# A change to a kernel

A Trainium2 kernel in raw Bass. Each change is traced through the code before it is run; then its result is given, and at the end why.

## The inputs

From the reference program:

~~~python
kernel_name = 'mk_seq_postln_d1_jaxref_r8_218c4b'
~~~

The reference program's inputs, by name, type and shape:

~~~text
L0_attn_x: float32 [16, 256, 128]
L0_attn_ln0_w: float32 [128]
L0_attn_ln0_b: float32 [128]
L0_attn_ln1_w: float32 [128]
L0_attn_ln1_b: float32 [128]
L0_attn_ln2_w: float32 [128]
L0_attn_ln2_b: float32 [128]
L0_attn_time_decay: float32 [128]
L0_attn_time_first: float32 [128]
L0_attn_tmk: float32 [128]
L0_attn_tmv: float32 [128]
L0_attn_tmr: float32 [128]
L0_attn_Wk: float32 [128, 128]
L0_attn_Wv: float32 [128, 128]
L0_attn_Wr: float32 [128, 128]
L0_attn_Wo: float32 [128, 128]
L0_attn_cmk: float32 [128]
L0_attn_cmr: float32 [128]
L0_attn_Wfk: float32 [512, 128]
L0_attn_Wfr: float32 [128, 128]
L0_attn_Wfv: float32 [128, 512]
L0_ffn_Ws1: float32 [128, 512]
L0_ffn_bs1: float32 [512]
L0_ffn_Ws2: float32 [256, 128]
L0_ffn_bs2: float32 [128]
L0_ffn_We1: float32 [12, 128, 768]
L0_ffn_be1: float32 [12, 768]
L0_ffn_We2: float32 [12, 384, 128]
L0_ffn_be2: float32 [12, 128]
L0_ffn_Wr: float32 [128, 12]
L0_ffn_br: float32 [12]
~~~

## The kernel

This version passes the check below. Parts that the changes do not touch are left out, as marked.

~~~python
import concourse.bass as bass
from concourse import mybir
from contextlib import ExitStack
def build(nc, x, out, vecs, rows, sqw, wfk, wfv, wrt, ws1, ws2, we1, we2, be1, be2, bs2):
    F32, BF16 = mybir.dt.float32, mybir.dt.bfloat16
    I32, U32 = mybir.dt.int32, mybir.dt.uint32
    ALU = mybir.AluOpType
    ACT = mybir.ActivationFunctionType
    AX = mybir.AxisListType
    ds = bass.ds
    B, T, C = x.shape
    P = 128
    N = B * T
    NT = N // P
    CT = 4
    CH = NT // CT
    W = CT * P
    SQ = W // T
    E = we1.shape[0]
    HR = we2.shape[1]
    HK = HR // P
    H1 = 2 * HR
    HF = wfk.shape[1] // P
    HS = ws2.shape[0] // P
    K = 2
    SLOTS = K * N
    TILES = (SLOTS + E * (P - 1)) // P
    U = 5
    XB, YO = 2 * U, 2 * U
# ... lines 30 to 33 left out
    UNUSED = TILES - SLOTS // P
    PADS = E + UNUSED
    EX = E + 1
# ... lines 37 to 42 stand in the diff
    unused_v = dispatch[E * REGION:, :].rearrange("(i p) c -> p i c", p=P)
    pad_rows = nc.dram_tensor("pad_rows", (E * P, RW), F32, kind="Internal").ap()
    pad_rows_v = pad_rows.rearrange("(i p) c -> p i c", p=P)
    routed = nc.dram_tensor("routed_rows", (SLOTS + PADS * P, C), F32, kind="Internal").ap()
    routed_v = routed[0:SLOTS, :].rearrange("(k n p t) c -> p k n t c", p=P, k=K, t=CT)
    ctx = ExitStack()
    with ctx:
        def sb(name, shape, dt=F32):
            return ctx.enter_context(nc.sbuf_tensor(name, shape, dt))
# ... lines 52 to 76 left out
        be1_sb = sb("be1_sb", [E, H1])
        ones_row = sb("ones_row", [1, E])
        of_expert = sb("of_expert", [EX, TILES])
        tile_bias = sb("tile_bias", [P, H1 // P, TILES])
# ... lines 81 to 87 left out
        ident = sb("ident", [P, P])
# ... lines 89 to 91 left out
        lane_f = sb("lane_f", [P, P])
# ... lines 93 to 97 left out
        base_tile = sb("base_tile", [P, E])
        run = sb("run", [P, E])
        ntl = sb("ntl", [P, EX])
        low_p = sb("low_p", [P, 1])
        word_c = sb("word_c", [P, 1])
        code_c = sb("code_c", [P, 1])
        code_b = sb("code_b", [EX, P])
        keep_first = sb("keep_first", [P, E])
        keep_i = sb("keep_i", [P, E], I32)
        ones_ex = sb("ones_ex", [P, EX])
# ... lines 108 to 122 left out
        wait_here = sb("wait_here", [1, 1])
        lg = sb("lg", [P, NT, E])
# ... lines 125 to 130 stand in the diff
        z0 = tmp("z0", [P, CT, C])
        z0w = tmp("z0w", [P, CT, C])
# ... lines 133 to 137 left out
        both = {n: tmp(f"both{n}", [P, CT, 2]) for n in "012"}
# ... lines 139 to 160 left out
        kf = tmp("kf", [P, HF, W])
        th2 = tmp("th2", [P, W])
        x2c = tmp("x2c", [P, W])
        s13 = tmp("s13", [P, CT, C])
        x3c = tmp("x3c", [P, CT, C])
# ... lines 166 to 193 stand in the diff
        goes = [sb(f"goes{b}", [P, U, 2]) for b in range(DB)]
# ... lines 195 to 210 left out
        banks = [ctx.enter_context(nc.psum_tensor(f"bank{i}", [P, 512], F32)) for i in range(8)]
        pk, pv, pr, pT, pf0, pf1, pkv, po = banks
        pf = (pf0, pf1)
        s = {}
        for n in ("w_loaded rows_loaded turned_sign mix_w_ready x_loaded consts pool_consts edges scaled "
                  "bn0 bn1 bn2 bn3 pow0 pow1 pow2 pow3 nmr0 nmr1 nmr2 nmr3 "
                  "z0_ready z0w_ready x0_ready z1_ready hT_psum hT_ready k_ready v_ready r_ready "
                  "pp_ready delta_ready gaps_ready exp_ready ev_ready states_ready rec_ready s13_ready y_half nd_ready den_half den_ready th_ready yT_ready "
# ... lines 219 to 229 stand in the diff
            s2[n] = sem("e_" + n)
# ... lines 231 to 233 left out
        y_loaded = [sem(f"y_loaded{m}") for m in range(CH)]
        stored = sem("stored")
        LAST_B = len(BATCH) - 1
# ... lines 237 to 243 stand in the diff
            return pkv if j and c >= EARLY else pv
        fin = [banks[c][:, :].rearrange("p (n c) -> p n c", c=C) for c in range(CH)]
# ... lines 246 to 248 left out
        def attention_sync(sp):
# ... lines 250 to 259 left out
            sp.wait_ge(s["pads_built"], 1)
            for to, lo, hi in ((pad_rows_v, 0, E), (unused_v, E, PADS)):
                sp.dma_start(to[:, :, 0:C], zero_row.unsqueeze(1).to_broadcast([P, hi - lo, C])).then_inc(s["pads_written"], 16)
                sp.dma_start(to[:, :, C:RW], pad_cols[:, lo:hi, :]).then_inc(s["pads_written"], 16)
# ... lines 264 to 277 left out
        def chosen(v, b):
            nv = nc.vector
            lo, hi = BATCH[b][0] * CT, BATCH[b][1] * CT
            m = hi - lo
            def routed_by(ins):
                routed_ops[0] += 1
                ins.then_inc(s["route"], 1)
                v.wait_ge(s["route"], routed_ops[0])
            v.wait_ge(s["logits_ready"], BATCH[b][1])
            for k, of in enumerate((lg[:, lo:hi, :], lg2[:, 0:m, :])):
                found = rows_all[:, lo:hi, CODE] if k == 0 else which[:, 0:m]
                routed_by(nv.tensor_reduce(top[k][:, 0:m], of, AX.X, ALU.max))
                routed_by(nv.tensor_tensor(eq[:, 0:m, :], of, over(top[k][:, 0:m], E), ALU.is_equal))
                routed_by(nv.tensor_tensor(eq[:, 0:m, :], eq[:, 0:m, :], under(keep_first[:, :], m), ALU.mult))
                routed_by(nv.tensor_reduce(found, eq[:, 0:m, :], AX.X, ALU.max))
                routed_by(nv.tensor_tensor(pick[k][:, 0:m, :], under(keep_first[:, :], m), over(found, E), ALU.is_equal))
                if k == 0:
                    routed_by(nv.scalar_tensor_tensor(lg2[:, 0:m, :], pick[0][:, 0:m, :], -1e30, of, ALU.mult, ALU.add))
            nv.tensor_tensor(fall[:, 0:m], top[1][:, 0:m], top[0][:, 0:m], ALU.subtract).then_inc(s["fall_ready"], 1)
            nv.tensor_tensor(sel[:, BT - m:BT, :], pick[0][:, 0:m, :], pick[1][:, 0:m, :], ALU.add).then_inc(s["chosen"], 1)
        def placed(v, b, ps):
            nv = nc.vector
            lo, hi = BATCH[b][0] * CT, BATCH[b][1] * CT
            m = hi - lo
            def routed_by(ins):
                routed_ops[0] += 1
                ins.then_inc(s["route"], 1)
                v.wait_ge(s["route"], routed_ops[0])
            v.wait_ge(s["rel_ready"], b + 1)
            routed_by(nv.tensor_scalar(total[:, 0:m], rel[:, 0:m], 1.0, None, ALU.add))
            routed_by(nv.reciprocal(rows_all[:, lo:hi, W0], total[:, 0:m]))
            routed_by(nv.tensor_tensor(w_second[:, 0:m], rel[:, 0:m], rows_all[:, lo:hi, W0], ALU.mult))
            nv.tensor_tensor(rows_all[:, lo:hi, DW], w_second[:, 0:m], rows_all[:, lo:hi, W0], ALU.subtract)
            v.wait_ge(s["prefix_ready"], b + 1)
            routed_by(nv.tensor_tensor(eq[:, 0:m, :], ps[:, 0:m * E].rearrange("p (n e) -> p n e", e=E), under(run[:, :], m), ALU.add))
            nv.tensor_tensor(run[:, :], run[:, :], ps[:, m * E:(m + 1) * E], ALU.add)
            for k in range(K):
                last = nv.tensor_tensor(pick[k][:, 0:m, :], pick[k][:, 0:m, :], eq[:, 0:m, :], ALU.mult)
            routed_by(last)
            for k in range(K):
                last = nv.tensor_reduce(slot[:, k, 0:m], pick[k][:, 0:m, :], AX.X, ALU.add)
            routed_by(last)
            nv.tensor_copy(slot_i[:, :, lo:hi], slot[:, :, 0:m]).then_inc(s["slots_ready"], 1)
        def fallen(a, b):
            m = (BATCH[b][1] - BATCH[b][0]) * CT
            a.wait_ge(s["fall_ready"], b + 1)
            nc.scalar.activation(rel[:, 0:m], fall[:, 0:m], ACT.Exp, scale=1.0 / TAU).then_inc(s["rel_ready"], 1)
        def prefixes(t, b, ps):
            nt = nc.tensor
            m = (BATCH[b][1] - BATCH[b][0]) * CT
            t.wait_ge(s["chosen"], b + 1)
# ... lines 329 to 334 left out
            last.then_inc(s["prefix_ready"], 1)
        def scatter_rows(g, first, last):
            ng = nc.gpsimd
            for i in range(first, last):
                n, k = i // K, i % K
                for b, (lo, hi) in enumerate(BATCH):
# ... lines 341 to 347 stand in the diff
            nv = nc.vector
# ... lines 349 to 387 left out
            def number_rows():
                v.wait_ge(s["iotas"], 1)
                nv.tensor_copy(pad_cols[:, :, TOKEN - C], pad_i[:, :]).then_inc(s["pads_built"], 1)
# ... lines 391 to 398 left out
                nv.tensor_scalar(code_c[:, :], part_f[:, :], -1.0, float(E), ALU.mult, ALU.add).then_inc(s["scaled"], 1)
                v.wait_ge(s["scaled"], 4)
                nv.scalar_tensor_tensor(word_c[:, :], part_f[:, :], 16.0 * (REGION // P), low_p[:, :], ALU.mult, ALU.add)
                nv.tensor_scalar(code_b[:, :], lane_f[0:EX, :], 0.0, code_c[0:EX, 0:1], ALU.mult, ALU.add).then_inc(s["scaled"], 1)
# ... lines 403 to 424 left out
            def stats3(c):
                after(v, "nmr3", c)
                v.wait_ge(s["x3_ready"], c + 1)
                stats("3", x3c, c)
# ... lines 429 to 437 left out
            def gaps(c):
# ... lines 439 to 442 left out
                nv.scalar_tensor_tensor(by_sequence(gap[:, 1, :]), by_sequence(pk[:, :]), col(FIRST), pp[:, :, 0:T],
                                        ALU.add, ALU.subtract).then_inc(s["delta_ready"], 1)
# ... lines 445 to 451 left out
            def states(c):
                after(v, "nd_ready", c)
                v.wait_ge(s["ev_ready"], c + 1)
                for q in range(SQ):
                    at = slice(q * T, (q + 1) * T)
# ... lines 457 to 460 left out
            def carried(c):
                after(v, "yT_ready", c)
                v.wait_ge(s["states_ready"], c + 1)
                for n in range(2):
                    last = nv.tensor_tensor(by_sequence(nd[:, n, :]), ab[:, n, :, 0:T], by_sequence(old_in_output), ALU.mult)
# ... lines 466 to 484 left out
            def x3(c):
                v.wait_ge(s["th2_ready"], c + 1)
                v.wait_ge(s["kv_ready"], c + 1)
                after(v, "x3_ready", c)
                nv.scalar_tensor_tensor(x2c[:, :], th2[:, :], 1.0, pkv[:, :], ALU.add, ALU.mult).then_inc(s["x2_step"], 1)
                v.wait_ge(s["x2_step"], c + 1)
                v.wait_ge(s["s13_ready"], c + 1)
                after(v, "xn_ready", c)
                nv.scalar_tensor_tensor(x3c[:, :, :].rearrange("p n c -> p (n c)"), x2c[:, :], 0.5,
                                        s13[:, :, :].rearrange("p n c -> p (n c)"),
                                        ALU.mult, ALU.add).then_inc(s["x3_ready"], 1)
            def logits(c):
                v.wait_ge(s["logits_psum"], c + 1)
                nv.tensor_tensor(lg[:, ds(c * CT, CT), :], pT[:, 0:CT * E].rearrange("p (n e) -> p n e", e=E),
                                 br_sb.unsqueeze(1).to_broadcast([P, CT, E]), ALU.add).then_inc(s["logits_ready"], 1)
            done = [0]
            def tiled_by(ins):
                done[0] += 1
                ins.then_inc(s2["tiles_step"], 1)
                v.wait_ge(s2["tiles_step"], done[0])
            def shared_act(c, j):
                v.wait_ge(s2["sh_up"], c * HS + j + 1)
                v.wait_ge(s2["sh_gelu"], c * HS + j + 1)
                if j == 0:
                    after2(v, "sh_out", c)
                nv.scalar_tensor_tensor(ash[:, j, :], up_bank(c, j)[:, :], col(BS1 + j), gsh[:, j, :], ALU.add,
                                        ALU.mult).then_inc(s2["sh_act"], 1)
            def shared_take(c):
                if c == 0:
                    v.wait_ge(s["bias_loaded"], 16)
# ... lines 515 to 555 stand in the diff
            one_over(1); output(1); stats1(4); weigh_v(2); states(2); stats2(1); maximum(3); carried(2); gaps(3)
            stats0(6); x3(0); stats3(0); mix(1); one_over(2); output(2); stats1(5); weigh_v(3); stats0(7)
            stats2(2); states(3); maximum(4); carried(3); gaps(4); x3(1); mix(2); stats3(1); one_over(3)
            logits(0); output(3); weigh_v(4); states(4); stats2(3); carried(4); maximum(5); stats1(6); gaps(5)
            one_over(4); x3(2); mix(3); stats3(2); logits(1); stats1(7); output(4); chosen(v, 0); weigh_v(5)
            stats2(4); states(5); logits(2); maximum(6); carried(5); gaps(6); x3(3); mix(4); stats3(3)
            placed(v, 0, pT[:, PT_PREFIX]); one_over(5); output(5); weigh_v(6); stats2(5)
            states(6); maximum(7); carried(6); gaps(7); x3(4); mix(5); stats3(4); one_over(6); output(6)
# ... lines 564 to 573 stand in the diff
            na = nc.scalar
            def decays():
                a.wait_ge(s["w_loaded"], 5 * 16)
                na.activation(dec[:, 5:6], col(DECAY), ACT.Exp).then_inc(s["consts"], 1)
# ... lines 578 to 620 left out
            def by_channel(c):
                a.wait_ge(s["xnT_psum"], c + 1)
                na.activation(xnT_all[:, ds(c * W, W)], pT[:, :], ACT.Copy).then_inc(s["xnT_ready"], 1)
            def below(c):
# ... lines 625 to 627 left out
                na.activation(below_m[:, :, :], gap[:, :, :], ACT.Relu).then_inc(s["gaps_ready"], 1)
            def factors(c):
# ... lines 630 to 632 left out
                na.activation(e_minus[:, :, :], below_m[:, :, :], ACT.Exp, scale=-1.0).then_inc(s["exp_ready"], 1)
            def x1(c):
# ... lines 635 to 637 left out
                na.activation(x1c[:, :, :], po[:, :].rearrange("p (n c) -> p n c", c=C), ACT.Copy).then_inc(s["x1_ready"], 1)
            def gate(c):
                a.wait_ge(s["r_ready"], c + 1)
                after(a, "y_half", c)
                na.activation(th[:, :], pr[:, :], ACT.Tanh, scale=0.5).then_inc(s["th_ready"], 1)
            def gate2(c):
                a.wait_ge(s["r2_ready"], c + 1)
                after(a, "x2_step", c)
                na.activation(th2[:, :], pr[:, :], ACT.Tanh, scale=0.5).then_inc(s["th2_ready"], 1)
            def relu(c, j):
                a.wait_ge(s["fk_ready"], c * HF + j + 1)
                if j == 0:
                    after(a, "kv_ready", c)
                na.activation(kf[:, j, :], pf[j % 2][:, :], ACT.Relu).then_inc(s["relu_done"], 1)
            def square(c, j):
                a.wait_ge(s["relu_done"], c * HF + j + 1)
                na.activation(kf[:, j, :], kf[:, j, :], ACT.Square).then_inc(s["sq_act"], 1)
            def shared_gelu(c, j):
# ... lines 656 to 665 stand in the diff
            relu(0, 1); gate(2); square(0, 0); relu(0, 2); x1(1); square(0, 2); relu(0, 3); square(0, 1)
            square(0, 3); norm1(4); norm2(1); below(3); affine2(1); affine2k(1); factors(3); gate2(1)
# ... lines 668 to 679 left out
            shared_gelu(0, 0); gate(7); norm3(5); shared_gelu(0, 1); relu(6, 0); relu(6, 1); by_channel(5)
            square(6, 0); relu(6, 2); square(6, 1); relu(6, 3); x1(7); square(6, 2); square(6, 3); norm2(7)
            gate2(6); affine2(7); affine2k(7); shared_gelu(1, 0); fallen(a, 2); relu(7, 0); square(7, 0)
            relu(7, 1); square(7, 1); relu(7, 2); square(7, 2); relu(7, 3); square(7, 3); norm3(6)
            shared_gelu(1, 1); gate2(7); by_channel(6); shared_gelu(2, 0); shared_gelu(2, 1)
# ... lines 685 to 691 stand in the diff
            ng.tensor_tensor(nm[:, :], mv_[:, :, 0], minus4[:, :], ALU.mult).then_inc(step, 1)
# ... lines 693 to 696 left out
        def attention_gpsimd(g):
            ng = nc.gpsimd
            ng.memset(ident[:, :], 0.0).then_inc(s["pool_consts"], 1)
# ... lines 700 to 711 left out
            def deviation(c, n):
                g.wait_ge(s["bn" + n], c * 2 + 2)
                after(g, ("z0_ready", "z1_ready", "z2_ready", "xn_ready")[int(n)], c)
                if n == "3":
                    over_deviation(g, veps[n], negm3, rstd[n], nmr3, mv[n], s["pow" + n], c, s["nmr" + n])
                else:
                    ng.tensor_tensor(veps[n][:, :], mv[n][:, :, 1], eps4[:, :], ALU.add).then_inc(s["pow" + n], 1)
                    g.wait_ge(s["pow" + n], c * 2 + 1)
                    ng.tensor_tensor(rstd[n][:, :], veps[n][:, :], half[:, :], ALU.pow).then_inc(s["pow" + n], 1)
                    g.wait_ge(s["pow" + n], c * 2 + 2)
                    ng.tensor_tensor(both[n][:, :, :], mv[n][:, :, 0:3:2], over(rstd[n][:, :], 2), ALU.mult).then_inc(s["nmr" + n], 1)
# ... lines 723 to 730 left out
            def shift0(c):
                g.wait_ge(s["z0w_ready"], c + 1)
                if c == CH - 1:
                    g.wait_ge(s["pads_written"], 4 * 16)
                ng.tensor_tensor(x0_all[:, ds(c * CT, CT), :], z0w[:, :, :],
                                 ln0b.unsqueeze(1).to_broadcast([P, CT, C]), ALU.add).then_inc(s["x0_ready"], 1)
# ... lines 737 to 748 left out
            deviation(4, "1"); deviation(1, "2"); shift0(5); add_new(2); deviation(0, "3"); residual(1)
            deviation(6, "0"); deviation(5, "1"); deviation(2, "2"); add_new(3); residual(2); deviation(1, "3")
            deviation(7, "0"); weigh0(6); shift0(6); deviation(3, "2"); add_new(4); weigh0(7); deviation(6, "1")
            shift0(7); deviation(2, "3"); deviation(7, "1"); residual(3); deviation(4, "2"); add_new(5)
            residual(4); deviation(3, "3"); scatter_rows(g, 0, 7); deviation(5, "2"); scatter_rows(g, 7, 9)
# ... lines 754 to 761 stand in the diff
            t.wait_ge(s["pool_consts"], 2)
            t.wait_ge(s["edges"], 1)
            def turned(of):
                for n in range(CT):
                    last = nt.transpose(pT[:, n * P:(n + 1) * P], of[:, n, :], ident[:, :])
                return last
            readers = {"pT": None, "pr": None}
# ... lines 769 to 775 stand in the diff
                    t.wait_ge(s["mix_w_ready"], 1)
                o = to[:, :].rearrange("p (q t) -> p q t", t=T)
                nt.matmul(o, mixa[:, n, :], hT[:, :, 1:T + 1], start=True, stop=False)
                nt.matmul(o, mixb[:, n, :], hT[:, :, 0:T], start=False, stop=True).then_inc(s[name], 1)
# ... lines 780 to 799 left out
            def turn3(c):
                t.wait_ge(s["xn_ready"], c + 1)
                take_bank("pT", "xnT_ready", c + 1)
                turned(x_all[:, c * CT:(c + 1) * CT, :]).then_inc(s["xnT_psum"], 1)
            def router(c):
                t.wait_ge(s["xnT_ready"], c + 1)
                take_bank("pT", "logits_ready", c + 1)
                for n in range(CT):
                    last = nt.matmul(pT[:, n * E:(n + 1) * E], xnT_all[:, c * W + n * P:c * W + (n + 1) * P], wrt_sb[:, :],
                                     start=True, stop=True)
                last.then_inc(s["logits_psum"], 1)
# ... lines 811 to 819 left out
            def receptance2(c):
                t.wait_ge(s["h2_ready"], c + 1)
                take_bank("pr", "th2_ready", c + 1)
                for n in range(CT):
                    q, at = n * P // T, n * P % T
# ... lines 825 to 827 left out
            def mixed_channels(c):
                t.wait_ge(s["sq_act"], (c + 1) * HF)
# ... lines 830 to 844 left out
            def bank_read(c, j, of, first, other):
# ... lines 846 to 851 left out
                else:
                    t.wait_ge(*(other if j else first))
            def shared_up(c, j):
                t.wait_ge(s["expert_w_loaded"], 5 * 16)
                bank_read(c, j, "sh_act", (s["delta_ready"], CH), (s["th2_ready"], CH))
                nt.matmul(up_bank(c, j)[:, :], ws1_sb[:, j * P:(j + 1) * P],
                          xnT_all[:, c * W:(c + 1) * W], start=True, stop=True).then_inc(s2["sh_up"], 1)
            def shared_gate(c, j):
                t.wait_ge(s["expert_w_loaded"], 5 * 16)
                bank_read(c, j, "sh_gelu", (s["ev_ready"], CH), (s["x2_step"], CH))
                nt.matmul(gate_bank(c, j)[:, :], ws1_sb[:, (HS + j) * P:(HS + j + 1) * P],
                          xnT_all[:, c * W:(c + 1) * W], start=True, stop=True).then_inc(s2["sh_gate"], 1)
            def shared_back(c):
                if c == 0:
                    t.wait_ge(s["x1_ready"], CH)
                t.wait_ge(s2["sh_act"], (c + 1) * HS)
                if c == 2:
                    t.wait_ge(s["relu_done"], CH * HF)
                after2(t, "sh_taken", max(c - 1, min(c, 1)))
# ... lines 871 to 888 stand in the diff
            rwkv(0); values(2); keys(2); turn2(0); receptance2(0); hidden(0, 0); turn1(3); receptance(2)
            hidden(0, 1); rwkv(1); hidden(0, 2); hidden(0, 3); keys(3); values(3); mixed_channels(0); turn2(1)
            receptance2(1); hidden(1, 0); hidden(1, 1); hidden(1, 2); receptance(3); turn3(0); rwkv(2); turn1(4)
            hidden(1, 3); keys(4); mixed_channels(1); turn2(2); values(4); receptance2(2); router(0)
            hidden(2, 0); receptance(4); hidden(2, 1); hidden(2, 2); hidden(2, 3); turn1(5); rwkv(3); turn3(1)
            keys(5); values(5); mixed_channels(2); turn2(3); receptance2(3); router(1); hidden(3, 0)
            receptance(5); hidden(3, 1); turn1(6); rwkv(4); hidden(3, 2); hidden(3, 3); turn3(2); keys(6)
            router(2); mixed_channels(3); turn2(4); values(6); prefix(0); hidden(4, 0); receptance2(4)
            hidden(4, 1); receptance(6); hidden(4, 2); turn3(3); rwkv(5); turn1(7); hidden(4, 3); keys(7)
            mixed_channels(4); turn2(5); values(7); router(3); hidden(5, 0); hidden(5, 1); shared_up(0, 0)
            hidden(5, 2); hidden(5, 3); rwkv(6); turn3(4); receptance2(5); router(4); mixed_channels(5)
            turn2(6); receptance(7); shared_gate(0, 0); prefix(1); hidden(6, 0); hidden(6, 1); shared_gate(0, 1)
# ... lines 901 to 919 stand in the diff
                return sp.value_load(word[0:1, n:n + 1])
            def owner_in(at):
                return sp.snap(at & 15).with_bounds(min_val=0, max_val=E - 1)
            def load_rows(n, at):
                row = sp.snap((at >> 4) * P).with_bounds(min_val=0, max_val=E * REGION + (UNUSED - 1) * P)
                if n >= XB:
                    sp.wait_ge(s2["goes_ready"], (n - XB) // U + 1)
# ... lines 927 to 931 left out
                sp.dma_start(w1[n % U][:, :], we1_sb[:, ds(e, 1), :].rearrange("p a h -> p (a h)")).then_inc(w1_loaded[n % U], 16)
# ... lines 933 to 950 stand in the diff
                at = slice(c * CT, (c + 1) * CT)
                sp.dma_start(y_first[:, at, :], routed_v[:, 0, c:c + 1, :, :].rearrange("p n t c -> p (n t) c")).then_inc(y_loaded[c], 16)
                sp.dma_start(y_second[:, at, :], routed_v[:, 1, c:c + 1, :, :].rearrange("p n t c -> p (n t) c")).then_inc(y_loaded[c], 16)
            for c in range(CH):
                sp.wait_ge(s2["fin_out"], c + 1)
                sp.dma_start(out_v[:, c * CT:(c + 1) * CT, :], fo[c][:, :, :]).then_inc(stored, 16)
            sp.wait_ge(stored, CH * 16)
# ... lines 958 to 963 stand in the diff
            for c in range(CH):
                g.wait_ge(s2["fin_ready"], c * 2 + 2)
                over_deviation(g, fve[c], fne[c], frs[c], fnm[c], fmv[c], s2["fin_pow"], c, s2["fin_nmr"])
        def experts_vector(v):
            nv = nc.vector
            def group_of(r):
                b, at, steps = r % DB, r * U % XB, r * 3
                return b, flat[:, at * RW:(at + U) * RW].rearrange("p (m c) -> p m c", c=RW), steps
            def where_to(r):
# ... lines 973 to 975 left out
                nv.tensor_tensor(other[b][:, :], rows[:, :, CODE], own_code[:, r * U:(r + 1) * U], ALU.not_equal).then_inc(s2["goes_step"], 1)
            def where_moved(r):
                b, rows, steps = group_of(r)
                v.wait_ge(s2["goes_step"], steps + 1)
                nv.tensor_tensor(moved[b][:, :, :], rows[:, :, SECOND:SECOND + 2], other[b][:, :].unsqueeze(2).to_broadcast([P, U, 2]),
                                 ALU.mult).then_inc(s2["goes_step"], 1)
            def where_goes(r):
                b, rows, steps = group_of(r)
                v.wait_ge(s2["goes_step"], steps + 2)
                nv.tensor_tensor(goes[b][:, :, :], moved[b][:, :, :], rows[:, :, TOKEN:TOKEN + 2], ALU.add).then_inc(s2["goes_step"], 1)
                v.wait_ge(s2["goes_step"], steps + 3)
                nv.tensor_copy(goes_to[b][:, :], goes[b][:, :, 0]).then_inc(s2["goes_ready"], 1)
            def act_of(n):
                for j in range(HK):
                    at = slice(j * P, (j + 1) * P)
# ... lines 991 to 995 left out
            def give_y(n):
                after2(v, scattered[n % YO], n // YO * 16)
                v.wait_ge(s2["goes_ready"], n // U + 1)
                v.wait_ge(s2["wb_ready"], n + 1)
# ... lines 1000 to 1006 stand in the diff
            for n in range(TILES):
# ... lines 1008 to 1028 left out
        def experts_scalar(a):
            na = nc.scalar
            a.wait_ge(s2["bias_ready"], 1)
            def take_x(n):
                a.wait_ge(s2["xT_psum"], n + 1)
                after2(a, "up_ready", (n - U + 1) * HK)
                na.activation(xT[n % U][:, :], ps_x[:, 0:P], ACT.Copy).then_inc(s2["xT_ready"], 1)
            def gelu_of(n):
                for j in range(HK):
                    a.wait_ge(s2["gate_ready"], n * HK + j + 1)
                    after2(a, "act_ready", (n - 2) * HK + j + 1)
                    na.activation(gl[n % 2][:, j * P:(j + 1) * P], ps_g[j][:, 0:P], ACT.Gelu,
                                  bias=tile_bias[:, HK + j, n:n + 1]).then_inc(s2["gelu_ready"], 1)
            def owner_of(packed_word, m):
                return a.snap((packed_word >> (BITS * (m + 1))) & (2 ** BITS - 1)).with_bounds(min_val=0, max_val=E - 1)
            def weigh_bias(n, e):
                a.wait_ge(s2["goes_ready"], n // U + 1)
                after2(a, "yo_ready", n - 1)
                na.activation(wb[n % 2][:, :], be2_all[:, ds(e * C, C)], ACT.Copy, scale=goes[n // U % DB][:, n % U, 1:2]).then_inc(s2["wb_ready"], 1)
            a.wait_ge(s2["owner_ready"], 1)
            take_x(0)
# ... lines 1050 to 1055 stand in the diff
                if n % U == 0:
                    packed_word = a.value_load(packed[0:1, ds(n // U, 1)])
                weigh_bias(n, owner_of(packed_word, n % U))
            for c in range(CH):
# ... lines 1060 to 1064 left out
        def experts_tensor(t):
            nt = nc.tensor
            def turn_x(n):
                t.wait_ge(x_loaded2[n % XB], (n // XB + 1) * 16)
                after2(t, "xT_ready", n)
                nt.transpose(ps_x[:, 0:P], xg[n % XB][:, 0:C], ident[:, :]).then_inc(s2["xT_psum"], 1)
            def experts_of(r):
                word = t.value_load(packed[0:1, ds(r, 1)])
# ... lines 1073 to 1085 left out
            def second(m, n, e):
                t.wait_ge(s2["act_ready"], n * HK + HK)
                after2(t, "yo_ready", n)
                for j in range(HK):
                    last = nt.matmul(ps_y[:, 0:C], actT[m][:, j * P:(j + 1) * P],
# ... lines 1091 to 1104 stand in the diff
                up_of(w, n)
                if n == 0:
                    t.wait_ge(s2["sh_taken"], CH)
                if n + 2 < TILES:
# ... lines 1109 to 1114 left out
            def add_turned(c):
                for n in range(CT):
                    at = slice(n * P, (n + 1) * P)
                    nt.matmul(banks[c][:, at], xnT_all[:, c * W + n * P:c * W + (n + 1) * P], ident[:, :], start=n == 0, stop=False)
            t.wait_ge(s2["gelu_ready"], TILES * HK)
            t.wait_ge(s2["act_ready"], TILES * HK)
            t.wait_ge(s2["xT_ready"], TILES)
            for c in range(CH - 1):
                add_turned(c)
            t.wait_ge(s2["yo_ready"], TILES)
# ... lines 1125 to 1180 left out
~~~

## The check

Each version is built for the chip and then run in the instruction-level simulator with its race detector on. The run must end, and the outputs must be finite and agree with the reference within bounds. A version can fail by a data race, a semaphore race, a deadlock, NaN or inf, wrong values, a read of memory that it has not written, or a refusal by the build. The simulator fills memory that was never written with NaN and refuses most reads of bytes that still belong to an earlier tile.

## Change 1, to the kernel above

~~~diff
--- before.py
+++ after.py
@@ -37,6 +37,10 @@
     EPS, NEG, TAU = 1e-5, -1e38, 1.5
     BATCH = ((0, 2), (2, 4), (4, 6), (6, 8))
     BT = 2 * CT
+    LATE = BATCH[-1][0] * CT * K
+    AHEAD = -(-(LATE * P - E * (P - 1)) // P) // U * U
+    LISTS = ((0, AHEAD), (AHEAD, TILES))
+    PRELOOP = LATE + CT * K
     x_v = x.rearrange("b t c -> (b t) c").rearrange("(n p) c -> p n c", p=P)
     out_v = out.rearrange("b t c -> (b t) c").rearrange("(n p) c -> p n c", p=P)
     dispatch = nc.dram_tensor("dispatched_rows", (E * REGION + UNUSED * P, RW), F32, kind="Internal").ap()
@@ -125,6 +129,29 @@
         below_p = sb("below_p", [P, 2, W])
         below_m = sb("below_m", [P, 2, W])
         gsh, ash = below_p, below_m
+        run_i = sb("run_i", [P, E], I32)
+        run_t = sb("run_t", [P, E], I32)
+        run_f = sb("run_f", [P, E])
+        pad_at = sb("pad_at", [1, E], I32)
+        edge_of = sb("edge_of", [P, 3, EX])
+        first, cumt, origin = edge_of[:, 0, :], edge_of[:, 1, :], edge_of[:, 2, :]
+        edge_on = sb("edge_on", [EX, 3, EX])
+        edge_at = sb("edge_at", [EX, 3])
+        capped = sb("capped", [P, 2, EX])
+        taken = sb("taken", [P, EX])
+        from_tile = sb("from_tile", [P, E])
+        word_at = sb("word_at", [EX, 2])
+        word = sb("word", [1, TILES], I32)
+        own_code = sb("own_code", [P, TILES])
+        owner = sb("owner", [1, TILES + U])
+        GROUPS = TILES // U
+        BITS = (E - 1).bit_length()
+        SPAN = U + 1
+        assert SPAN * BITS <= 24
+        places = sb("places", [1, SPAN])
+        owner_at = sb("owner_at", [1, GROUPS, SPAN])
+        packed_f = sb("packed_f", [1, GROUPS])
+        packed = sb("packed", [1, GROUPS], I32)
         block_buffers = ExitStack()
         def tmp(name, shape, dt=F32):
             return block_buffers.enter_context(nc.sbuf_tensor(name, shape, dt))
@@ -166,28 +193,6 @@
         block_buffers.close()
         be2_all = sb("be2_all", [P, E * C])
         after_hT = sb("after_hT", [P, SQ, T + 1])
-        run_i = sb("run_i", [P, E], I32)
-        run_t = sb("run_t", [P, E], I32)
-        run_f = sb("run_f", [P, E])
-        pad_at = sb("pad_at", [1, E], I32)
-        edge_of = sb("edge_of", [P, 2, EX])
-        first, cumt = edge_of[:, 0, :], edge_of[:, 1, :]
-        edge_on = sb("edge_on", [EX, 2, EX])
-        edge_at = sb("edge_at", [EX, 2])
-        tile_no = sb("tile_no", [EX, TILES])
-        beyond = sb("beyond", [EX, TILES])
-        word_at = sb("word_at", [EX, 1])
-        word = sb("word", [1, TILES], I32)
-        own_code = sb("own_code", [P, TILES])
-        owner = sb("owner", [1, TILES + U])
-        GROUPS = TILES // U
-        BITS = (E - 1).bit_length()
-        SPAN = U + 1
-        assert SPAN * BITS <= 24
-        places = sb("places", [1, SPAN])
-        owner_at = sb("owner_at", [1, GROUPS, SPAN])
-        packed_f = sb("packed_f", [1, GROUPS])
-        packed = sb("packed", [1, GROUPS], I32)
         DB = 4
         other = [sb(f"other{b}", [P, U]) for b in range(DB)]
         moved = [sb(f"moved{b}", [P, U, 2]) for b in range(DB)]
@@ -219,11 +224,11 @@
                   "po_ready x1_ready z2_ready h2_psum h2_ready h2k_ready mixed2 fk_ready relu_done split "
                   "sq_act r2_ready th2_ready kv_ready x2_step x3_ready xn_ready xnT_psum xnT_ready "
                   "logits_psum logits_ready rows_zero expert_w_loaded bias_loaded iotas "
-                  "pads_built pads_written route chosen fall_ready rel_ready prefix_ready slots_ready dispatched").split():
+                  "pads_built pads_written route chosen fall_ready rel_ready prefix_ready slots_ready dispatched dispatched_late").split():
             s[n] = sem(n)
         s2 = {}
         for n in ("bias_spread wb_ready rows_known pads_placed tiles_known tiles_step "
-                  "word_psum code_psum code_ready bias_psum bias_ready owner_ready own_ready goes_step goes_ready "
+                  "code_ready bias_psum bias_ready owner_ready own_ready goes_step goes_ready "
                   "sh_gate sh_up sh_gelu sh_act sh_out sh_taken "
                   "xT_psum xT_ready gate_ready up_ready gelu_ready act_ready y_ready yo_ready "
                   "fin_sum fin_ready fin_pow fin_nmr fin_out").split():
@@ -237,7 +242,7 @@
         ps_g, ps_a = banks[0:HK], [banks[3], banks[5], banks[6]]
         ps_y, ps_x = po, pf0
         EARLY = 2
-        sh_y, ps_tot, ps_code, ps_pre = (po, po) + (pf0, po) * (CH // 2 - 1), pT, pf1, pf1
+        sh_y, ps_tell = (po, po) + (pf0, po) * (CH // 2 - 1), pT
         def up_bank(c, j):
             return pr if j and c >= EARLY else pk
         def gate_bank(c, j):
@@ -341,7 +346,7 @@
                     if n == lo * CT and k == 0:
                         g.wait_ge(s["slots_ready"], b + 1)
                 ng.indirect_dma_start(dispatch, bass.IndirectOffsetOnAxis(ap=slot_i[:, k, n:n + 1], axis=0), rows_all[:, n, :],
-                                      None).then_inc(s["dispatched"], 16)
+                                      None).then_inc(s["dispatched_late" if i >= LATE else "dispatched"], 16)
         PT_PREFIX = slice(64, 64 + (BT + 1) * E)
         def attention_vector(v):
             nv = nc.vector
@@ -515,41 +520,52 @@
                 v.wait_ge(s2["sh_out"], c + 1)
                 at = slice(c * W, (c + 1) * W)
                 nv.scalar_tensor_tensor(xnT_all[:, at], sh_y[c][:, :], bs2_col[:, 0:1], xnT_all[:, at], ALU.add, ALU.add).then_inc(s2["sh_taken"], 1)
-            def find_tiles():
-                tiled_by(nv.tensor_copy(pad_at[:, :], run[0:1, :]))
-                v.wait_ge(s2["tiles_step"], done[0])
-                tiled_by(nv.tensor_scalar(run_i[:, :], run[:, :], float(P - 1), None, ALU.add))
-                nv.memset(wait_here[:, :], 0.0).then_inc(s2["rows_known"], 1)
+            def find_tiles(late):
+                lo, hi = LISTS[late]
+                if late:
+                    tiled_by(nv.tensor_copy(pad_at[:, :], run[0:1, :]))
+                    tiled_by(nv.tensor_scalar(run_i[:, :], run[:, :], float(P - 1), None, ALU.add))
+                    nv.memset(wait_here[:, :], 0.0).then_inc(s2["rows_known"], 1)
+                else:
+                    nv.memset(taken[:, :], 0.0)
+                    nv.tensor_copy(from_tile[:, :], base_tile[:, :])
+                    tiled_by(nv.tensor_copy(run_i[:, :], run[:, :]))
                 tiled_by(nv.tensor_scalar(run_t[:, :], run_i[:, :], P.bit_length() - 1, None, ALU.arith_shift_right))
                 tiled_by(nv.tensor_copy(run_f[:, :], run_t[:, :]))
-                tiled_by(nv.tensor_tensor(ntl[:, 0:E], run_f[:, :], base_tile[:, :], ALU.subtract))
-                tiled_by(nv.tensor_tensor_scan(cumt, ones_ex[:, :], ntl[:, :], 0.0, ALU.mult, ALU.add))
+                tiled_by(nv.tensor_tensor(ntl[:, 0:E], run_f[:, :], from_tile[:, :], ALU.subtract))
+                tiled_by(nv.tensor_tensor_scan(cumt, ones_ex[:, :], ntl[:, :], float(lo), ALU.mult, ALU.add))
                 tiled_by(nv.tensor_tensor(first, cumt, ntl[:, :], ALU.subtract))
-                nv.tensor_scalar(tile_no[:, :], lane_f[0:EX, 0:TILES], 1.0, None, ALU.add)
-                tiled_by(nv.tensor_tensor(edge_on[:, :, :], edge_of[0:EX, :, :], ident[0:EX, 0:EX].unsqueeze(1).to_broadcast([EX, 2, EX]), ALU.mult))
+                tiled_by(nv.tensor_tensor(origin, first, taken[:, :], ALU.subtract))
+                tiled_by(nv.tensor_tensor(edge_on[:, :, :], edge_of[0:EX, :, :], ident[0:EX, 0:EX].unsqueeze(1).to_broadcast([EX, 3, EX]), ALU.mult))
                 tiled_by(nv.tensor_reduce(edge_at[:, :], edge_on[:, :, :], AX.X, ALU.add))
-                nv.scalar_tensor_tensor(word_at[:, :], edge_at[:, 0:1], -16.0, word_c[0:EX, :], ALU.mult, ALU.add)
-                tiled_by(nv.tensor_scalar(beyond[:, :], tile_no[:, :], edge_at[:, 0:1], None, ALU.is_gt))
-                nv.scalar_tensor_tensor(of_expert[:, :], tile_no[:, :], edge_at[:, 1:2], beyond[:, :], ALU.is_le,
+                nv.scalar_tensor_tensor(word_at[:, late:late + 1], edge_at[:, 2:3], -16.0, word_c[0:EX, :], ALU.mult, ALU.add)
+                tiled_by(nv.tensor_scalar(of_expert[:, lo:hi], lane_f[0:EX, lo:hi], edge_at[:, 0:1], None, ALU.is_ge))
+                nv.scalar_tensor_tensor(of_expert[:, lo:hi], lane_f[0:EX, lo:hi], edge_at[:, 1:2], of_expert[:, lo:hi], ALU.is_lt,
                                         ALU.mult).then_inc(s2["code_ready"], 1)
-            def tell_tiles():
+            def leave_tiles():
+                tiled_by(nv.tensor_scalar(capped[:, :, :], edge_of[:, 0:2, :], float(AHEAD), None, ALU.min))
+                tiled_by(nv.tensor_tensor(taken[:, 0:E], capped[:, 1, 0:E], capped[:, 0, 0:E], ALU.subtract))
+                tiled_by(nv.tensor_tensor(from_tile[:, :], base_tile[:, :], taken[:, 0:E], ALU.add))
                 nv.memset(owner[:, :], 0.0)
                 for m in range(SPAN):
                     last = nv.memset(places[:, m:m + 1], float(2 ** (BITS * m)))
                 tiled_by(last)
-                v.wait_ge(s2["word_psum"], 1)
-                nv.scalar_tensor_tensor(word[:, :], lane_f[0:1, 0:TILES], 16.0, ps_tot[0:1, 0:TILES], ALU.mult,
+            def tell_tiles(late):
+                lo, hi = LISTS[late]
+                n, g0, g1 = hi - lo, lo // U, hi // U
+                v.wait_ge(s2["bias_psum"], late + 1)
+                nv.scalar_tensor_tensor(word[:, lo:hi], lane_f[0:1, lo:hi], 16.0, ps_tell[0:1, 0:n], ALU.mult,
                                         ALU.add).then_inc(s2["tiles_known"], 1)
-                tiled_by(nv.tensor_copy(owner[:, 1:TILES + 1], ps_tot[0:1, P:P + TILES]))
-                for lo, hi, at in ((0, U, 0), (U, SPAN, U)):
-                    last = nv.tensor_tensor(owner_at[:, :, lo:hi], owner[:, at:at + TILES].rearrange("o (g m) -> o g m", m=U)[:, :, 0:hi - lo],
-                                            places[:, lo:hi].unsqueeze(1).to_broadcast([1, GROUPS, hi - lo]), ALU.mult)
+                tiled_by(nv.tensor_copy(owner[:, lo + 1:hi + 1], ps_tell[0:1, n:2 * n]))
+                for m0, m1, at in ((0, U, lo), (U, SPAN, lo + U)):
+                    last = nv.tensor_tensor(owner_at[:, g0:g1, m0:m1], owner[:, at:at + n].rearrange("o (g m) -> o g m", m=U)[:, :, 0:m1 - m0],
+                                            places[:, m0:m1].unsqueeze(1).to_broadcast([1, g1 - g0, m1 - m0]), ALU.mult)
                 tiled_by(last)
-                tiled_by(nv.tensor_reduce(packed_f[:, :], owner_at[:, :, :], AX.X, ALU.add))
-                nv.tensor_copy(packed[:, :], packed_f[:, :]).then_inc(s2["owner_ready"], 1)
-                v.wait_ge(s2["code_psum"], 1)
-                nv.tensor_copy(own_code[:, :], ps_code[:, 0:TILES]).then_inc(s2["own_ready"], 1)
-                v.wait_ge(s2["own_ready"], 1)
+                tiled_by(nv.tensor_reduce(packed_f[:, g0:g1], owner_at[:, g0:g1, :], AX.X, ALU.add))
+                nv.tensor_copy(packed[:, g0:g1], packed_f[:, g0:g1]).then_inc(s2["owner_ready"], 1)
+                nv.tensor_copy(own_code[:, lo:hi], ps_tell[:, 2 * n:3 * n]).then_inc(s2["own_ready"], 1)
+                nv.tensor_copy(tile_bias[:, :, lo:hi], ps_tell[:, 3 * n:9 * n].rearrange("p (j n) -> p j n", n=n)).then_inc(s2["bias_ready"], 1)
+                v.wait_ge(s2["own_ready"], late + 1)
             stats0(0); turn_rows(); stats0(1); stats1(0); prepare(); stats0(2); stats0(3); stats1(1); maximum(0); gaps(0)
             number_rows(); stats0(4); stats1(2); weigh_v(0); states(0); carried(0); maximum(1); gaps(1); one_over(0); output(0)
             stats1(3); stats0(5); weigh_v(1); stats2(0); states(1); carried(1); maximum(2); gaps(2); mix(0)
@@ -564,10 +580,10 @@
             logits(3); chosen(v, 1); stats2(6); weigh_v(7); logits(4); states(7); carried(7); x3(5); stats3(5)
             mix(6); placed(v, 1, pT[:, PT_PREFIX]); one_over(7); output(7); shared_act(0, 0); logits(5)
             stats2(7); chosen(v, 2); shared_act(0, 1); x3(6); mix(7); stats3(6)
-            shared_act(1, 0); placed(v, 2, pT[:, PT_PREFIX]); x3(7); shared_act(1, 1); stats3(7)
-            shared_take(0); logits(6); shared_act(2, 0); shared_act(2, 1); logits(7); chosen(v, 3)
+            shared_act(1, 0); placed(v, 2, pT[:, PT_PREFIX]); find_tiles(0); leave_tiles(); x3(7); shared_act(1, 1); stats3(7)
+            shared_take(0); logits(6); tell_tiles(0); shared_act(2, 0); shared_act(2, 1); logits(7); chosen(v, 3)
             shared_take(1); shared_act(3, 0); shared_act(3, 1); placed(v, 3, pT[:, PT_PREFIX])
-            find_tiles(); shared_act(4, 0); shared_act(4, 1); shared_take(2); tell_tiles(); shared_take(3); shared_act(5, 0)
+            find_tiles(1); shared_act(4, 0); shared_act(4, 1); shared_take(2); tell_tiles(1); shared_take(3); shared_act(5, 0)
             shared_act(5, 1); shared_take(4); shared_act(6, 0); shared_act(6, 1); shared_take(5)
             shared_act(7, 0); shared_act(7, 1); shared_take(6); shared_take(7)
         def attention_scalar(a):
@@ -656,10 +672,6 @@
                 a.wait_ge(s2["sh_gate"], c * HS + j + 1)
                 after2(a, "sh_act", c * HS - HS + j + 1)
                 na.activation(gsh[:, j, :], gate_bank(c, j)[:, :], ACT.Gelu, bias=col(BS1 + HS + j)).then_inc(s2["sh_gelu"], 1)
-            def take_biases():
-                a.wait_ge(s2["bias_psum"], 1)
-                na.activation(tile_bias[:, :, :].rearrange("p j n -> p (j n)"), ps_pre[:, 0:H1 // P * TILES],
-                              ACT.Copy).then_inc(s2["bias_ready"], 1)
             norm0(0); decays(); norm0(1); norm1(0); affine1(0); norm0(2); norm1(1); below(0); factors(0); gate(0)
             affine1(1); norm0(3); norm1(2); below(1); factors(1); norm0(4); affine1(2); gate(1); x1(0); norm1(3)
             norm2(0); affine2(0); affine2k(0); below(2); gate2(0); norm0(5); relu(0, 0); factors(2); affine1(3)
@@ -685,7 +697,7 @@
             norm3(7); by_channel(7); shared_gelu(3, 0); shared_gelu(3, 1); fallen(a, 3)
             shared_gelu(4, 0); shared_gelu(4, 1); shared_gelu(5, 0)
             shared_gelu(5, 1); shared_gelu(6, 0); shared_gelu(6, 1)
-            shared_gelu(7, 0); shared_gelu(7, 1); take_biases()
+            shared_gelu(7, 0); shared_gelu(7, 1)
         def over_deviation(g, ve, nm, rs, nmr_, mv_, step, c, ready):
             ng = nc.gpsimd
             ng.tensor_tensor(ve[:, :], mv_[:, :, 1], eps4[:, :], ALU.add)
@@ -754,8 +766,8 @@
             add_new(6); scatter_rows(g, 9, 11); deviation(4, "3"); scatter_rows(g, 11, 13); residual(5)
             scatter_rows(g, 13, 15); deviation(6, "2"); scatter_rows(g, 15, 16); add_new(7); deviation(5, "3")
             residual(6); scatter_rows(g, 16, 23); deviation(7, "2"); scatter_rows(g, 23, 28); residual(7)
-            scatter_rows(g, 28, 29); deviation(6, "3"); scatter_rows(g, 29, 36); deviation(7, "3")
-            scatter_rows(g, 36, 64)
+            scatter_rows(g, 28, 29); deviation(6, "3"); scatter_rows(g, 29, 38); deviation(7, "3")
+            scatter_rows(g, 38, PRELOOP)
         def attention_tensor(t):
             nt = nc.tensor
             t.wait_ge(s["w_loaded"], 5 * 16)
@@ -769,7 +781,7 @@
             def take_bank(bank, reader, count):
                 if readers[bank]:
                     for name in readers[bank][0].split():
-                        t.wait_ge(s[name], readers[bank][1])
+                        t.wait_ge(s[name] if name in s else s2[name], readers[bank][1])
                 readers[bank] = (reader, count)
             def mixed(c, n, to, name):
                 if c == 0 and n == 0:
@@ -871,18 +883,16 @@
                 for j in range(HS):
                     last = nt.matmul(sh_y[c][:, :], ws2_sb[:, j, :], ash[:, j, :], start=j == 0, stop=j == HS - 1)
                 last.then_inc(s2["sh_out"], 1)
-            def tell_words():
-                t.wait_ge(s2["code_ready"], 1)
-                take_bank("pT", "slots_ready", LAST_B + 1)
-                nt.matmul(ps_tot[0:1, 0:TILES], word_at[:, 0:1], of_expert[:, :], start=True, stop=True)
-                nt.matmul(ps_tot[0:1, P:P + TILES], low_p[0:EX, 0:1], of_expert[:, :], start=True, stop=True).then_inc(s2["word_psum"], 1)
-                t.wait_ge(s["relu_done"], CH * HF)
-                nt.matmul(ps_code[:, 0:TILES], code_b[:, :], of_expert[:, :], start=True, stop=True).then_inc(s2["code_psum"], 1)
-            def tell_biases():
-                t.wait_ge(s2["code_ready"], 1)
-                t.wait_ge(s2["own_ready"], 1)
+            def tell(late):
+                lo, hi = LISTS[late]
+                n = hi - lo
+                t.wait_ge(s2["code_ready"], late + 1)
+                take_bank("pT", "bias_ready", late + 1)
+                nt.matmul(ps_tell[0:1, 0:n], word_at[:, late:late + 1], of_expert[:, lo:hi], start=True, stop=True)
+                nt.matmul(ps_tell[0:1, n:2 * n], low_p[0:EX, 0:1], of_expert[:, lo:hi], start=True, stop=True)
+                nt.matmul(ps_tell[:, 2 * n:3 * n], code_b[:, :], of_expert[:, lo:hi], start=True, stop=True)
                 for j in range(H1 // P):
-                    last = nt.matmul(ps_pre[:, j * TILES:(j + 1) * TILES], be1_sb[:, j * P:(j + 1) * P], of_expert[0:E, :],
+                    last = nt.matmul(ps_tell[:, (3 + j) * n:(4 + j) * n], be1_sb[:, j * P:(j + 1) * P], of_expert[0:E, lo:hi],
                                      start=True, stop=True)
                 last.then_inc(s2["bias_psum"], 1)
             turn1(0); keys(0); values(0); receptance(0); turn1(1); keys(1); turn1(2); receptance(1); values(1)
@@ -901,19 +911,20 @@
             turn3(5); hidden(6, 2); hidden(6, 3); router(5); rwkv(7); shared_gate(1, 0); shared_up(0, 1)
             receptance2(6); mixed_channels(6); turn2(7); shared_back(0); prefix(2); hidden(7, 0); hidden(7, 1)
             shared_up(1, 0); hidden(7, 2); hidden(7, 3); shared_gate(1, 1); receptance2(7); mixed_channels(7)
-            shared_up(1, 1); turn3(6); shared_gate(2, 0); router(6); shared_gate(2, 1); shared_up(2, 0)
+            shared_up(1, 1); turn3(6); shared_gate(2, 0); router(6); tell(0); shared_gate(2, 1); shared_up(2, 0)
             shared_gate(3, 0); shared_back(1); turn3(7); shared_up(2, 1); router(7); shared_up(3, 0)
             shared_gate(3, 1); shared_back(2); shared_up(3, 1); prefix(3); shared_gate(4, 0); shared_back(3)
-            shared_up(4, 0); shared_gate(4, 1); shared_up(4, 1); tell_words(); shared_gate(5, 0); shared_back(4)
+            shared_up(4, 0); shared_gate(4, 1); shared_up(4, 1); tell(1); shared_gate(5, 0); shared_back(4)
             shared_gate(5, 1); shared_up(5, 0); shared_up(5, 1); shared_gate(6, 0); shared_gate(6, 1)
             shared_back(5); shared_up(6, 0); shared_gate(7, 0); shared_up(6, 1); shared_gate(7, 1)
-            shared_up(7, 0); shared_back(6); shared_up(7, 1); tell_biases(); shared_back(7)
+            shared_up(7, 0); shared_back(6); shared_up(7, 1); shared_back(7)
         def experts_sync(sp):
             sp.wait_ge(s["hT_psum"], CH)
             sp.wait_ge(s["x0_ready"], CH)
             sp.dma_start(be2_all[:, :], be2.rearrange("e c -> (e c)").partition_broadcast(P)).then_inc(s2["bias_spread"], 16)
-            sp.wait_ge(s2["rows_known"], 1)
-            for n in range(E):
+            def place_pad(n):
+                if n == 0:
+                    sp.wait_ge(s2["rows_known"], 1)
                 to = sp.value_load(pad_at[0:1, n:n + 1], min_val=0, max_val=E * REGION - P)
                 sp.dma_start(dispatch[ds(to, P), :], pad_rows[n * P:(n + 1) * P, :]).then_inc(s2["pads_placed"], 16)
             def word_of(n):
@@ -933,18 +944,23 @@
             sp.wait_ge(s2["tiles_known"], 1)
             for n in range(U):
                 load_weights(n, owner_in(word_of(n)))
-            sp.wait_ge(s["dispatched"], SLOTS // P * 16)
-            sp.wait_ge(s2["pads_placed"], E * 16)
+            sp.wait_ge(s["dispatched"], LATE * 16)
             for n in range(U):
                 load_rows(n, word_of(n))
             owners = {}
             for n in range(U, TILES + U):
                 if n >= 2 * U:
                     load_weights(n - U, owners.pop(n - U))
+                if n == AHEAD:
+                    sp.wait_ge(s2["tiles_known"], 2)
+                    sp.wait_ge(s["dispatched_late"], (SLOTS // P - LATE) * 16)
+                    sp.wait_ge(s2["pads_placed"], E * 16)
                 if n < TILES:
                     at = word_of(n)
                     owners[n] = owner_in(at)
                     load_rows(n, at)
+                if n >= 2 * U and n % 2 == 0 and (n - 2 * U) // 2 < E:
+                    place_pad((n - 2 * U) // 2)
             for m in range(YO):
                 sp.wait_ge(scattered[m], len(range(m, TILES, YO)) * 16)
             for c in range(CH):
@@ -958,6 +974,8 @@
         def experts_gpsimd(g):
             ng = nc.gpsimd
             for n in range(TILES):
+                if n % 2 == 0 and PRELOOP + n // 2 < SLOTS // P:
+                    scatter_rows(g, PRELOOP + n // 2, PRELOOP + n // 2 + 1)
                 g.wait_ge(s2["yo_ready"], n + 1)
                 ng.indirect_dma_start(routed, bass.IndirectOffsetOnAxis(ap=goes_to[n // U % DB][:, n % U:n % U + 1], axis=0), yo[n % YO][:, :],
                                       None).then_inc(scattered[n % YO], 16)
@@ -1000,7 +1018,7 @@
                 v.wait_ge(s2["y_ready"], n + 1)
                 nv.scalar_tensor_tensor(yo[n % YO][:, :], ps_y[:, 0:C], goes[n // U % DB][:, n % U, 1:2], wb[n % 2][:, :],
                                         ALU.mult, ALU.add).then_inc(s2["yo_ready"], 1)
-            v.wait_ge(s2["bias_ready"], 1)
+            v.wait_ge(s2["bias_ready"], 2)
             where_to(0)
             where_moved(0)
             where_goes(0)
@@ -1050,6 +1068,9 @@
             take_x(1)
             a.wait_ge(s2["bias_spread"], 16)
             for n in range(TILES):
+                if n == AHEAD:
+                    a.wait_ge(s2["bias_ready"], 2)
+                    a.wait_ge(s2["owner_ready"], 2)
                 gelu_of(n)
                 if n + 2 < TILES:
                     take_x(n + 2)
@@ -1091,14 +1112,15 @@
                               we2_sb[:, ds(e, 1), j, :].rearrange("p a c -> p (a c)"), start=j == 0, stop=j == HK - 1)
                 last.then_inc(s2["y_ready"], 1)
             t.wait_ge(s2["owner_ready"], 1)
-            t.wait_ge(s2["own_ready"], 1)
-            t.wait_ge(s2["bias_ready"], 1)
+            t.wait_ge(s2["bias_ready"], 2)
             t.wait_ge(s2["sh_taken"], CH - 1)
             turn_x(0)
             turn_x(1)
             t.wait_ge(s2["sh_gelu"], CH * HS)
             for n in range(TILES):
                 r, w = n // U, n % U
+                if n == AHEAD:
+                    t.wait_ge(s2["owner_ready"], 2)
                 if w == 0:
                     e = experts_of(r)
                 gate_of(w, n, r)
~~~

### Trace

1. The hunks, in order.
- Constants `LATE`, `AHEAD`, `LISTS`, `PRELOOP`.
- The tile-list buffers move above `block_buffers`. `edge_*` widen to 3, and `capped`, `taken`, `from_tile` and `word_at [EX,2]` are new.
- Semaphores: `dispatched_late` added, `word_psum` and `code_psum` removed.
- `ps_tell = pT` replaces `ps_tot`, `ps_code`, `ps_pre`.
- `scatter_rows` splits its semaphore at `i >= LATE`.
- Vector: `find_tiles(late)`, `leave_tiles`, `tell_tiles(late)`, and the `tile_bias` copy moves here.
- Scalar loses `take_biases`. The GpSimd scatter split changes.
- `take_bank` also looks in `s2`. `tell(late)` replaces two tensor functions.
- Sync: pads are placed inside the loop, with waits at `n == AHEAD`.
- New or raised expert-phase waits on vector, scalar and tensor.

2. Numbers. `BATCH` ends at 8, so CH=8, NT=32, N=4096, SLOTS=8192, SLOTS//P=64. `& 15` and `SPAN * BITS <= 24` fit E=16. Then TILES=(8192+2032)//128=79, but GROUPS with `rearrange(m=U)` needs TILES divisible by 5. With E=8: (8192+1016)//128=71. With E=12: (8192+1524)//128=75, BITS=4, which fits. The old code put `H1//P*TILES` in one bank: 6×75=450≤512. LATE=48 and PRELOOP=56, so the old `scatter_rows(g, 36, 64)` matches 64. LATE*P−E*127=6144−1524=4620; the ceiling over 128 is 37; //5*5 gives AHEAD=35. LISTS are (0,35) and (35,75). `ps_tell` uses 9n = 315 and 360 columns, both ≤512.

3. Are there at least 35 full tiles after batch 2? The count is 6144 rows. Each expert loses at most 127 to the floor shift, so at least 37 full tiles exist. `find_tiles(0)` floors `run`, with no +127. Tiles 0..34 therefore hold only rows of scatters 0..47, and `sp.wait_ge(s["dispatched"], LATE * 16)` counts all 48 of them. The early row loads are ordered.

4. Late list. `taken` = min(cumt,35)−min(first,35), and `from_tile` = base+taken. The late scan starts at 35, and `origin` = first−taken. The word is 16·n − 16·origin + word_c, which gives tile base+taken+(n−first). For EX, `taken[E]` stays at the memset 0, so the unused tiles start at index 0. The comparisons `lane >= first` and `lane < cumt` equal the old 1-based pair. The arithmetic holds.

5. Same-engine ordering on vector. The Trainium skill, "VectorE: DVE Perf Modes", warns that a same-engine read-after-write needs a semaphore.
- `memset(taken)` and the `from_tile` copy precede a `tiled_by`, whose wait stands before their readers.
- `run` was updated in `placed` ahead of two `routed_by` waits.
- `edge_at` is read by `word_at`, and by `of_expert` after the reduce's `tiled_by`. `code_ready` rides on the last op, behind `word_at`.
- `leave_tiles` reads `edge_of` after waits.
- `find_tiles(1)` rewrites `edge_at` after the `tiled_by` waits of `leave_tiles`, which cover the earlier reads, and only vector reads it.
- In `tell_tiles`, `owner[lo+1:hi+1]` is `tiled_by`'d before `owner_at` reads it. The second piece reads `owner[lo+5 : lo+5+n]`, column 0 of each group: for late=0 the indices are 5..35, all written. The range up to 39 was memset in `leave_tiles`.

6. Bank pT, early. The tensor order is router(6), tell(0), then turn3(7).
- `tell(0)` waits `logits_ready>=7` through `take_bank`. Vector runs logits(6) and then tell_tiles(0), which waits `bias_psum>=1`.
- turn3(7) waits `bias_ready>=1`, which the `s2` lookup resolves. That increment is on the last pT reader of tell_tiles(0).
- `code_ready` 1 comes from find_tiles(0) after placed(2), which needs prefix(2), earlier on tensor.
- Is there a cycle? Before tell_tiles(0), vector needs x3(7) (mixed_channels(7), receptance2(7)), shared_act(1,1) (shared_up(1,1)), shared_take(0) (shared_back(0)) and logits(6). All of these precede tell(0) on tensor. After it, shared_act(2,0) needs shared_gate(2,0) and shared_up(2,0), which do not wait on later vector work. No cycle.

7. Bank pT, late. `tell(1)` relies on the reader that `prefix(3)` registered. The `prefix` wrapper is left out. Independently, `t.wait_ge(code_ready, 2)` follows placed(3) on vector, so those pT reads are finished. tell_tiles(1) waits `bias_psum>=2`. On tensor, shared_back(3) comes before tell(1) and waits `sh_taken>=2` and `sh_act>=8`, both earlier on vector. shared_up(4,1) and shared_gate(4,1) wait on shared_act(3,·) or gelu. No cycle. Each matmul carries start=True and stop=True in its own columns, so nothing accumulates.

8. Does the expert phase write pT before tell_tiles(1) has read it? pT is banks[3] = `ps_a[0]`. `experts_tensor` waits `bias_ready>=2` first, so that access is ordered. The removed `own_ready` wait is covered, since `own_code` is copied before that increment.

9. Scalar expert phase. It waits `bias_ready>=1` and `owner_ready>=1`, then reads `tile_bias[:, HK+j, n]` for n<35 and `packed[0:7]`. Vector writes columns 35..74 and `packed[7:15]` later; these are disjoint bytes. Scalar's `take_x(0)` also waits `xT_psum`, which comes from tensor after `bias_ready>=2`. At n=35 it waits for both semaphores to reach 2. `tile_bias` is now written by vector, and vector's own wait for 2 covers its reads.

10. Sync. `tiles_known>=1` covers words 0..34, and `tiles_known>=2` at n=35 covers the rest. `word_of` at n<35 reads bytes disjoint from `word[35:75]`.
- `place_pad((n-10)//2)` runs at n=10,12,…,32 for pads 0..11. The last one falls before 35, so the `pads_placed>=192` wait can be met.
- Pad n writes `dispatch[run_final : +128]`. Early loads cover only rows below the batch-2 floor, which is ≤ run_final. Scatters write rows < run_final. The pad writes are disjoint from both.
- Could a pad spill into the next expert's region? `REGION` is left out; `max_val` bounds only the end of the regions.
- `pad_rows` was written on the same queue. The order runs `pads_written>=64` on gpsimd at shift0(7), then x0_ready, which sync waits for at CH.

11. Late scatters. Scatters 48..55 are issued before the loop. Scatters 56..63 go at n=0,2,…,14, each ahead of the `yo_ready` wait.
- `dispatched_late>=256` at sync n=35 needs gpsimd to reach n=14, so `yo_ready>=14`. That needs rows 0..19 and the weights loaded at sync n≤19, all before 35. No cycle.
- The source `rows_all[:, 28:32]` is read during the expert phase. Does anything overwrite it? `xg`/`flat`, `yo`, `y_first` may reuse it, but their definitions are left out. If `xg` aliases `rows_all`, 10 slots of RW cover tiles 0..9, whose scatters are below 48.
- `slot_i` is read late as well; whether it is a `tmp` buffer is left out.
- No early read of `x_all` by other engines is changed.

12. Space. The moved buffers total about 2–3 KiB per partition and now coexist with the block buffers. The total cannot be formed from the printed lines.

13. Weighing. No printed line shows a certain fault. The riskiest new accesses are the early row loads beside the pad and late-scatter writes to `dispatch`. They are closed by the floor in `find_tiles(0)`, by `dispatched >= LATE*16`, and by the three waits at `n == AHEAD`. The remaining risks are aliasing of `rows_all` or `slot_i` in unseen lines, and SBUF space. The forecast is a pass.

Verdict before the run: it passes the check (chance of passing: 66 in 100).

### Result

The version passed the check. It also gave the right result on a Trainium2 chip.

## Why change 1 passed

A near version failed with a data race:

~~~text
PsumBankConflict: PSUM bank conflict (core 0): DVE READ(bank3) and the earlier PE WRITE(bank3) both use PSUM bank 3, partitions 0-31, and nothing orders them: the earlier instruction is PE instruction #503 and engine DVE is only synchronized with PE instructions through #496.
Prior Instruction I-8884 :  PE Matmult out=[dt.float32@bank3_set+280:[[512, 128], [1, 35]]] in=[dt.float32@of_expert_set:[[75, 12], [1, 35]], dt.float32@be1_sb_set+640:[[768, 12], [1, 128]]] start_tensor_calc=True stop_tensor_calc=True tile_size=(32, 128) tile_position=(0, 0)  update:S[e_bias_psum]++1
[cut]
~~~

From that version to this one:

~~~diff
--- before.py
+++ after.py
@@ -229,5 +229,5 @@
         s2 = {}
         for n in ("bias_spread wb_ready rows_known pads_placed tiles_known tiles_step "
-                  "word_psum code_ready bias_psum bias_ready owner_ready own_ready goes_step goes_ready "
+                  "code_ready bias_psum bias_ready owner_ready own_ready goes_step goes_ready "
                   "sh_gate sh_up sh_gelu sh_act sh_out sh_taken "
                   "xT_psum xT_ready gate_ready up_ready gelu_ready act_ready y_ready yo_ready "
@@ -554,5 +554,5 @@
                 lo, hi = LISTS[late]
                 n, g0, g1 = hi - lo, lo // U, hi // U
-                v.wait_ge(s2["word_psum"], late + 1)
+                v.wait_ge(s2["bias_psum"], late + 1)
                 nv.scalar_tensor_tensor(word[:, lo:hi], lane_f[0:1, lo:hi], 16.0, ps_tell[0:1, 0:n], ALU.mult,
                                         ALU.add).then_inc(s2["tiles_known"], 1)
@@ -564,5 +564,4 @@
                 tiled_by(nv.tensor_reduce(packed_f[:, g0:g1], owner_at[:, g0:g1, :], AX.X, ALU.add))
                 nv.tensor_copy(packed[:, g0:g1], packed_f[:, g0:g1]).then_inc(s2["owner_ready"], 1)
-                v.wait_ge(s2["bias_psum"], late + 1)
                 nv.tensor_copy(own_code[:, lo:hi], ps_tell[:, 2 * n:3 * n]).then_inc(s2["own_ready"], 1)
                 nv.tensor_copy(tile_bias[:, :, lo:hi], ps_tell[:, 3 * n:9 * n].rearrange("p (j n) -> p j n", n=n)).then_inc(s2["bias_ready"], 1)
@@ -891,5 +890,5 @@
                 take_bank("pT", "bias_ready", late + 1)
                 nt.matmul(ps_tell[0:1, 0:n], word_at[:, late:late + 1], of_expert[:, lo:hi], start=True, stop=True)
-                nt.matmul(ps_tell[0:1, n:2 * n], low_p[0:EX, 0:1], of_expert[:, lo:hi], start=True, stop=True).then_inc(s2["word_psum"], 1)
+                nt.matmul(ps_tell[0:1, n:2 * n], low_p[0:EX, 0:1], of_expert[:, lo:hi], start=True, stop=True)
                 nt.matmul(ps_tell[:, 2 * n:3 * n], code_b[:, :], of_expert[:, lo:hi], start=True, stop=True)
                 for j in range(H1 // P):
~~~

The weakest place is bank `pT` (bank3). `tell(late)` now puts nine matmuls into it: word, owner, code and six bias blocks, 9×35 = 315 columns for the early list. Vector reads all of them from that bank. The Trainium skill, "PSUM — Partial Sum Buffer", states the rule: two engines on one bank × quadrant collide even at disjoint columns, so the guard goes by bank, not by address. The same page says matmuls complete in program order. `last.then_inc(s2["bias_psum"], 1)` therefore covers all nine, and `v.wait_ge(s2["bias_psum"], late + 1)` stands before the first read in `tell_tiles`.

The near version opened `tell_tiles` with `v.wait_ge(s2["word_psum"], late + 1)`, raised by the second matmul. Its message shows DVE synchronized only through #496, against #503: seven more matmuls, the code one and six bias ones. I-8884 writes `bank3_set+280` = (3+5)×35 from `be1_sb_set+640` = 5×128, the last bias matmul of `tell(0)`. The DVE read is cut from the message; it is likely the read of `ps_tell[0:1, 0:n]` on partition 0, inside partitions 0-31.

Before the change `word_psum` sufficed, because it rode the last matmul of `tell_words` into `pT`, while code and biases went to `pf1`.

The trace in hindsight. Steps 6 and 7 decided the bank: both quote the `bias_psum` wait at the head of `tell_tiles`. Neither tests that the increment rides the last of the nine matmuls, nor cites the bank rule, and step 13 ranked the `dispatch` accesses as riskiest instead. Step 2 inferred E=12; the message confirms it (`[[75, 12], [1, 35]]`, row 768). Steps 7, 10 and 11 rested on left-out lines (the `prefix` wrapper, `REGION`, aliasing of `rows_all` and `slot_i`), and step 12 could form no total. The run settles SBUF space, and settles the other doubts for these inputs.

To carry over. When matmul outputs from separate PSUM banks are packed into one bank × quadrant, with no TensorE wait for the reader between the matmuls, check that the first VectorE read waits on an increment that covers the last of these matmuls, not only the one that wrote its own columns.
